# A change to a kernel

A Trainium2 kernel in raw Bass. Each change is traced through the code before it is run; then its result is given, and at the end why.

## The inputs

From the reference program:

~~~python
kernel_name = 'mk_conv_attn_hybrid_d4_conv_nchw512_r4_ca5826'
~~~

The reference program's inputs, by name, type and shape:

~~~text
x: float32 [4, 128, 16, 32]
L0_conv_w_qkv: float32 [128, 384]
L0_conv_b_qkv: float32 [384]
L0_conv_w_out: float32 [128, 128]
L0_conv_b_out: float32 [128]
L0_conv_gamma1: float32 [128]
L0_conv_beta1: float32 [128]
L0_conv_gamma2: float32 [128]
L0_conv_beta2: float32 [128]
L1_conv_Wq: float32 [192, 128]
L1_conv_Wk: float32 [192, 128]
L1_conv_Wv: float32 [128, 128]
L1_conv_Wout: float32 [128, 128]
L1_conv_bout: float32 [128]
L2_attn_in_proj_weight: float32 [384, 128]
L2_attn_in_proj_bias: float32 [384]
L2_attn_out_weight: float32 [128, 128]
L2_attn_out_bias: float32 [128]
L2_ffn_W1: float32 [512, 128]
L2_ffn_b1: float32 [512]
L2_ffn_W2: float32 [512, 512]
L2_ffn_b2: float32 [512]
L2_ffn_W3: float32 [128, 512]
L2_ffn_b3: float32 [128]
L3_attn_Wq: float32 [128, 128]
L3_attn_Wk: float32 [128, 128]
L3_attn_Wv: float32 [128, 128]
L3_attn_Wff1: float32 [128, 128]
L3_attn_bff1: float32 [128]
L3_attn_Wff2: float32 [128, 128]
L3_attn_bff2: float32 [128]
L3_ffn_gate_w: float32 [8, 128]
L3_ffn_base_w1: float32 [8, 256, 128]
L3_ffn_spline_w1: float32 [8, 256, 128, 8]
L3_ffn_scaler_w1: float32 [8, 256, 128]
L3_ffn_base_w2: float32 [8, 256, 128]
L3_ffn_spline_w2: float32 [8, 256, 128, 8]
L3_ffn_scaler_w2: float32 [8, 256, 128]
L3_ffn_base_w3: float32 [8, 128, 256]
L3_ffn_spline_w3: float32 [8, 128, 256, 8]
L3_ffn_scaler_w3: float32 [8, 128, 256]
~~~

## The kernel

This version passes the check below. Parts that the changes do not touch are left out, as marked.

~~~python
from contextlib import ExitStack
import numpy as np
import concourse.bass as bass
from concourse import mybir
F32 = mybir.dt.float32
BF16 = mybir.dt.bfloat16
F16 = mybir.dt.float16
ALU = mybir.AluOpType
ACT = mybir.ActivationFunctionType
AX = mybir.AxisListType
B = 4
C = 128
S = 512
# ... lines 14 to 19 left out
KH = HID // P
# ... lines 21 to 27 left out
STEPS = S - 1
DT = 1.0 / STEPS
# ... lines 30 to 32 left out
UN = 73
# ... lines 34 to 37 left out
class Signals:
    def __init__(self, nc, stage):
        self.nc, self.stage, self.sem, self.per, self.n = nc, stage, {}, {}, {}
    def add(self, **per):
        for name, k in per.items():
            self.sem[name] = self.nc.alloc_semaphore(name=f"{self.stage}_{name}")
            self.per[name], self.n[name] = k, 0
# ... lines 45 to 47 left out
    def seq(self, eng, ins, name, i=None):
        self.up(ins, name)
        self.wait(eng, name, self.n[name], i)
    def wait(self, eng, name, n, i=None):
        if i is None:
            if n > 0:
                eng.wait_ge(self.sem[name], n)
        elif self.per[name]:
            eng.wait_ge(self.sem[name], i * self.per[name] + n)
# ... lines 57 to 61 left out
    sg.up(pe.matmul(mean_ps, ones, src, start=True, stop=True), "ln_mean")
    sg.wait(pe, "ln_sq", k, i)
    sg.up(pe.matmul(var_ps, ones, sq, start=True, stop=True), "ln_var")
# ... lines 65 to 68 left out
    sg.up(act.activation(sd, var_ps, ACT.Sqrt, bias=eps), "ln_sd")
def layer_norm_dve(dve, sg, src, xc, sd, mean_ps, dst, k, i, gamma=None, beta=None):
# ... lines 71 to 79 left out
def inverse_root_act(act, sg, sd, var_ps, eps, var_sig, n, done):
    sg.wait(act, var_sig, n)
    sg.up(act.activation(sd, var_ps, ACT.Sqrt, bias=eps), done)
def global_attention(nc, t):
    UNITS, TASKS = HEADS * QT, 2 * B
    GROUPS = 4
    with ExitStack() as ctx:
        def sb(name, shape, dt=F32):
            return ctx.enter_context(nc.sbuf_tensor(name, shape, dt))
        def ps(name):
            return ctx.enter_context(nc.psum_tensor(name, [P, S], F32))
        sg = Signals(nc, "global")
        sg.add(ga_loads=0, ga_loads_sp=0, x_load=0, preset=0, zeros=0, zero_rows=0, ew_load=0, ew_scaled=0, ew_store=0,
               g_stats=0, g_mean=0, g_ps=0, g_means=0, g_dev=0, g_dev2=0, g_var_ps=0, g_sd=0, g_rsd=0, gx=0, small=0,
               n1_mean=0, n1_cent=0, n1_sq=0, n1_var=0, n1_sd=0, n1_rsd=0, n1_mul=0, xn=0,
               q_ps=0, k_ps=0, v_ps=0, qm=0, khat=0, vhat=0, a_ps=0, a_max=0, nm_ps=0, qhat=0, c_ps=0, prob=0, pv=0, o_copy=0,
               sum_ps=0, r_done=0, o_ps=0, o_norm=0, n2_mean=0, n2_cent=0, n2_sq=0, n2_var=0, n2_sd=0, n2_rsd=0, n2_mul=0, on=0,
               out_ps=0, x1_part=0, x1_done=0, x2_done=0, n3_mean=0, n3_cent=0, n3_sq=0, n3_var=0, n3_sd=0, n3_rsd=0, z_done=0)
# ... lines 98 to 104 left out
        rr, oT, on = sb("rr", [P, S]), sb("oT", [P, S]), sb("on", [P, S])
# ... lines 106 to 136 left out
        layer, batch = lambda n: n // B, lambda n: n % B
# ... lines 138 to 164 left out
        def project(n):
            l, b = layer(n), batch(n)
# ... lines 167 to 170 left out
        def _(pe):
# ... lines 172 to 186 left out
            def queries(n):
                x, wq, _, _, ready = project(n)
                sg.wait(pe, ready, batch(n) + 1)
                if n == 0:
                    sg.wait(pe, "n1_sd", B)
                else:
                    sg.wait(pe, "qhat", 2 * n - 2)
                    if n >= 3:
                        sg.wait(pe, "x1_part" if layer(n - 3) == 0 else "x2_done", batch(n - 3) + 1)
                if layer(n):
                    pe.matmul(pM[:], w1qe[:], emb[:], start=True, stop=False)
                sg.up(pe.matmul(pM[:], wq, x[:], start=not layer(n), stop=True), "q_ps")
            def keys(n):
                x, _, wk, _, _ = project(n)
                sg.wait(pe, "qm", 2 * n + 2)
                if layer(n):
                    pe.matmul(pM[:], w1ke[:], emb[:], start=True, stop=False)
                sg.up(pe.matmul(pM[:], wk, x[:], start=not layer(n), stop=True), "k_ps")
            def values(n):
                x, _, _, wv, _ = project(n)
                sg.wait(pe, "khat", 2 * n + 2)
                for j in range(QT):
                    o = pM[:, j * C:(j + 1) * C]
                    ins = pe.matmul(o, x[:, j * P:(j + 1) * P], wv, start=True, stop=bool(layer(n)))
                    if layer(n) == 0:
# ... lines 212 to 250 left out
            def finish(n, u):
                l, b = layer(n), batch(n)
# ... lines 253 to 319 left out
        def _(act):
# ... lines 321 to 330 left out
            def projected(n, name, dst, p):
                l, k = layer(n), 0 if name == "qm" else 2
# ... lines 333 to 360 left out
            for n in range(TASKS + 2):
                for u in range(UNITS):
                    if n >= 2:
                        if u == 1:
                            copy_o(n - 2, 1)
                        elif u == 13 and layer(n - 2) == 0:
                            sg.wait(act, "n2_cent", batch(n - 2) + 1)
                            sg.up(act.activation(sq[0][:], xc[0][:], ACT.Square), "n2_sq")
                        elif u == 16 and layer(n - 2) == 0:
# ... lines 370 to 388 left out
        def _(dve):
            def inverse(x, sig, n, done):
                sg.wait(dve, sig, n)
                sg.up(dve.reciprocal(x, x), done)
# ... lines 393 to 446 left out
            def finish(n, u):
                l, b = layer(n), batch(n)
# ... lines 449 to 468 left out
                    sg.up(dve.tensor_scalar(on[:], xc[0][:], cols[:, 5:6], cols[:, 6:7], ALU.mult, ALU.add), "on")
# ... lines 470 to 514 left out
def batch_attention(nc, t):
    with ExitStack() as ctx:
        def sb(name, shape, dt=F32):
            return ctx.enter_context(nc.sbuf_tensor(name, shape, dt))
        def ps(name):
            return ctx.enter_context(nc.psum_tensor(name, [P, S], F32))
        sg = Signals(nc, "batch")
        sg.add(ba_loads=0, zs_done=1, qkv_ps=B, qkv_done=B, ba_step=4 * B + 6, ba_shift=1, ba_exp=1, attn_done=B, ot_ps=1,
               ot_done=1, proj_ps=1, x3_done=1)
# ... lines 524 to 540 left out
                sg.up(sp.dma_start(dst, src), "ba_loads", 16)
        @block.tensor
        def _(pe):
            sg.wait(pe, "ba_loads", 16 * len(loads))
            with pe.Fori(0, QT) as i:
                sg.wait(pe, "zs_done", 1, i)
                for b in range(B):
                    if b >= 2:
                        sg.wait(pe, "qkv_done", b - 1, i)
                    pe.matmul(pq[b % 2][:, 0:3 * C], zs[:, b, :], w[:], start=True, stop=False)
                    sg.up(pe.matmul(pq[b % 2][:, 0:3 * C], one[:], brow[:], start=False, stop=True), "qkv_ps")
                for b in range(B):
                    sg.wait(pe, "attn_done", b + 1, i)
                    ins = pe.transpose(pt[:, b * P:(b + 1) * P], o[:, b, :], t.ident[:])
                sg.up(ins, "ot_ps")
                sg.wait(pe, "ot_done", 1, i)
                sg.up(pe.matmul(pp[:], wo[:], oT[:].rearrange("p b n -> p (b n)"), start=True, stop=True), "proj_ps")
        @block.scalar
        def _(act):
            with act.Fori(0, QT) as i:
                for b in range(B):
                    sg.wait(act, "qkv_ps", b + 1, i)
                    sg.up(act.activation(qkv[:, b, :], pq[b % 2][:, 0:3 * C], ACT.Copy), "qkv_done")
                sg.wait(act, "ba_shift", 1, i)
                sg.up(act.activation(sc[:], sc[:], ACT.Exp, scale=DH ** -0.5), "ba_exp")
                sg.wait(act, "ot_ps", 1, i)
                sg.up(act.activation(oT[:].rearrange("p b n -> p (b n)"), pt[:], ACT.Copy), "ot_done")
        @block.vector
        def _(dve):
            with dve.Fori(0, QT) as i:
                tile = lambda x: x[:, :, bass.ds(i * P, P)]
                sg.seq(dve, dve.tensor_scalar(zs[:], tile(t.z), 0.0, None, ALU.add), "zs_done", i)
                sg.wait(dve, "qkv_done", B, i)
                keys, values = qkv[:, :, C:2 * C], qkv[:, :, 2 * C:3 * C]
                cube = prod[:].rearrange("p (b c) -> p b c", b=B)
                for b in range(B):
                    query = qkv[:, b:b + 1, 0:C].to_broadcast([P, B, C])
                    sg.seq(dve, dve.tensor_tensor(cube, query, keys, ALU.mult), "ba_step", i)
                    sg.seq(dve, dve.tensor_reduce(sc[:, b].rearrange("p k h -> p (k h)"),
                                                  prod[:].rearrange("p (g d) -> p g d", d=DH), AX.X, ALU.add), "ba_step", i)
                bykey = sc[:].rearrange("p b k h -> p b h k")
                sg.seq(dve, dve.tensor_reduce(mx[:], bykey, AX.X, ALU.max), "ba_step", i)
                for b in range(B):
                    ins = dve.tensor_tensor(sc[:, b], sc[:, b], mx[:, b:b + 1, :].to_broadcast([P, B, HEADS]), ALU.subtract)
                    if b < B - 1:
                        sg.seq(dve, ins, "ba_step", i)
                sg.seq(dve, ins, "ba_shift", i)
                sg.wait(dve, "ba_exp", 1, i)
                sg.seq(dve, dve.tensor_reduce(rs[:], bykey, AX.X, ALU.add), "ba_step", i)
                sg.seq(dve, dve.reciprocal(rs[:], rs[:]), "ba_step", i)
                for b in range(B):
                    sg.seq(dve, dve.tensor_tensor(prod[:].rearrange("p (k h d) -> p k h d", k=B, h=HEADS),
                                                  values.rearrange("p k (h d) -> p k h d", d=DH),
                                                  sc[:, b].rearrange("p k (h o) -> p k h o", o=1).to_broadcast([P, B, HEADS, DH]),
                                                  ALU.mult), "ba_step", i)
                    sg.seq(dve, dve.tensor_reduce(o[:, b, :], prod[:].rearrange("p (k c) -> p c k", k=B), AX.X, ALU.add), "ba_step", i)
                    ob = o[:, b, :].rearrange("p (h d) -> p h d", d=DH)
                    sg.seq(dve, dve.tensor_tensor(ob, ob, rs[:, b, :].rearrange("p (h o) -> p h o", o=1).to_broadcast([P, HEADS, DH]),
                                                  ALU.mult), "attn_done", i)
                sg.wait(dve, "proj_ps", 1, i)
                sg.seq(dve, dve.scalar_tensor_tensor(out=tile(t.x3), in0=pp[:].rearrange("p (b n) -> p b n", b=B), scalar=bo[:, 0:1],
                                                     in1=tile(t.x2), op0=ALU.add, op1=ALU.add), "x3_done", i)
        for name in sg.per:
            if sg.per[name]:
                sg.check(name)
def flow(nc, t):
    NV = KH * B
    GROUPS = [(0, 1), (2, 3)]
    G = len(GROUPS)
    LIFT = 4096.0
    BLOCKS = [("h", 1, 1), ("h", 1, 2), ("h", 0, 2), ("h", 0, 1), ("h", 1, 0), ("l", 0, 3), ("h", 0, 0), ("l", 1, 0), ("l", 1, 1),
              ("l", 1, 2), ("l", 0, 0), ("h", 2, 0), ("h", 3, 1), ("l", 0, 1), ("h", 3, 0), ("h", 2, 1), ("l", 2, 0), ("l", 2, 1),
              ("l", 3, 0), ("l", 3, 1), ("l", 1, 3), ("l", 0, 2), ("l", 3, 2), ("h", 3, 2), ("h", 3, 3), ("l", 2, 3), ("l", 2, 2),
              ("h", 2, 2), ("l", 3, 3), ("h", 0, 3), ("h", 2, 3), ("h", 1, 3)]
    with ExitStack() as ctx:
        def sb(name, shape, dt=F32):
            return ctx.enter_context(nc.sbuf_tensor(name, shape, dt))
        sg = Signals(nc, "flow")
        sg.add(fl_loads=0, y_mm=0, y_step=0, y_act=0, w13_ps=0, w13_done=0, v_ps=0, prep=0, part=0, rest=0,
               ones_set=0, wm_ps=0, zeros=0, cleared=0, scales=0, large_set=0, k_ps=0, slope=0, states=0)
# ... lines 621 to 628 stand in the diff
        b1, b2, b3 = sb("b1", [P, KH]), sb("b2", [P, KH]), sb("b3", [P, 1])
        yc, ysq, ysd, y0, b3dt = sb("yc", [P, B]), sb("ysq", [P, B]), sb("ysd", [P, B]), sb("y0", [P, B]), sb("b3dt", [P, 1])
        wb3, hb = sb("wb3", [P, KH]), sb("hb", [P, NV])
        r, y1, b2s, zero = sb("r", [P, 4, NV]), sb("y1", [P, NV]), sb("b2s", [P, NV]), sb("zero", [P, B], F16)
        third, minus, twice, base = sb("third", [P, NV]), sb("minus", [P, NV]), sb("twice", [P, NV]), sb("base", [P, NV])
        wmax, wpow, winv, wdiag = sb("wmax", [P, 2]), sb("wpow", [2, 1]), sb("winv", [2, 1]), sb("wdiag", [2, 4])
        wscale, wup, unscale2, coefs = sb("wscale", [P, 2]), sb("wup", [P, 2]), sb("unscale2", [P, 1]), sb("coefs", [P, 3])
        wtop, large = sb("wtop", [P, 1]), sb("large", [P, 1], mybir.dt.int32)
        COEFS = [c * WLOW / WMAX for c in (DT / 2, DT, DT / 6)]
        H1, H2 = sb("H1", [P, NV, 3], F16), sb("H2", [P, NV, 3], F16)
        h1, h2 = sb("h1", [P, NV, 3]), sb("h2", [P, 4, NV, 3])
        L1, L2 = sb("L1", [P, NV, 3], F16), sb("L2", [P, NV, 3], F16)
        inner, outer, both = sb("inner", [P, NV]), sb("outer", [P, NV]), sb("both", [P, NV])
        hist = sb("hist_h", [P, KH, S, B])
        slope, Y, ones1 = sb("slope_d", [P, S, B]), sb("Y", [P, B, S]), sb("ones1", [P, S])
        raw = ExpertWeights(sb, "f")
        p1, p2 = (ctx.enter_context(nc.psum_tensor(n, [P, KH, S], F32)) for n in ("p1", "p2"))
        pw = [p1[:, n, :] for n in range(2)]
        py, pv = p2[:, 0, :], p2[:, 1, :]
        cols = lambda x, q: x[:, B * q[0]:B * q[-1] + B]
        mb = lambda x: x.rearrange("p (m b) -> p m b", b=B)
        flat = lambda x: x.rearrange("p n s -> p (n s)")
        sums = lambda x: x[:, :, 0:B]
        splits = [(w2f[:], lambda q: W2[:, q]), (w13f[:], lambda q: W13[:, q])]
        a = t.dram
        col = lambda ap: ap.rearrange("(p o) -> p o", o=1)
        loads = [(w1[:], a["ff_w1"]), (w3n[:], a["L2_ffn_W3"]), (w2f[:], a["ff_w2"]), (w3[:], a["ff_w3"]), (b1[:], a["ff_b1"]),
                 (b3[:], col(a["L2_ffn_b3"]))] + [(b2[:, m:m + 1], col(a["L2_ffn_b2"][P * m:P * m + P])) for m in range(KH)]
        block = ctx.enter_context(nc.Block())
        @block.sync
        def _(sp):
            for dst, src in loads:
                sg.up(sp.dma_start(dst, src), "fl_loads", 16)
            for e in range(STEPS // UN):
                raw.load(sp, t.dram, e, sg, "ew_load")
                sg.wait(sp, "ew_scaled", e + 1)
                raw.store(sp, t, e, sg, "ew_store")
                sg.wait(sp, "ew_store", 16 * ExpertWeights.STORES * (e + 1))
        @block.gpsimd
        def _(pool):
            sg.up(pool.memset(ones1[:], 1.0), "ones_set")
            sg.up(pool.memset(minus[:], -4.0 / 3.0), "ones_set")
            sg.up(pool.memset(hist[:, :, STEPS:S, :], 0.0), "ones_set")
            sg.up(pool.memset(zero[:], 0.0), "zeros")
            for x in (H1, H2):
                sg.up(pool.memset(x[:, :, 1], LIFT), "zeros")
                sg.up(pool.memset(x[:, :, 2], 0.0), "zeros")
            sg.up(pool.memset(h1[:, :, 1], 0.0), "zeros")
            sg.up(pool.memset(h1[:, :, 2], -1.0), "zeros")
            for e in range(4):
                sg.up(pool.memset(h2[:, e, :, 1], 0.0), "zeros")
# ... lines 680 to 710 stand in the diff
                terms = [(W[:, q, k, P * m:P * m + P], H[:, columns, 0]) for q in range(NP)] if part == "h" else [
                    (WD[:, k, P * m:P * m + P], L[:, columns, 1])]
                for n, (weights, x) in enumerate(terms):
                    ins = pe.matmul(out[:, m, 0:B], weights, x, start=False, stop=(left[m] == 0 and n == len(terms) - 1), skip_group_check=True)
                if owed and all(left[c] == 0 for c in owed[0]):
                    sg.up(ins, done)
                    owed.pop(0)
            assert not owed
        @block.tensor
        def _(pe):
            sg.wait(pe, "fl_loads", 16 * len(loads))
            sg.up(pe.matmul(py[:, 0:B], t.ones[:], t.x3[:, :, 0], start=True, stop=True), "y_mm")
            sg.wait(pe, "y_act", 1)
            sg.up(pe.matmul(py[:, 0:B], t.ones[:], ysq[:], start=True, stop=True), "y_mm")
            for k in range(KH):
                if k >= 2:
                    sg.wait(pe, "w13_done", k - 1)
                sg.up(pe.matmul(pw[k % 2], w3n[:, P * k:P * k + P], w1[:], start=True, stop=True), "w13_ps")
            sg.wait(pe, "y_step", 3)
            for m in range(KH):
                pe.matmul(pv[:, B * m:B * m + B], w1[:, P * m:P * m + P], y0[:], start=True, stop=True)
            for m in range(KH):
                ins = pe.matmul(pv[:, NV + m:NV + m + 1], w1[:, P * m:P * m + P], b3[:], start=True, stop=True)
            sg.up(ins, "v_ps")
            sg.wait(pe, "scales", 2)
            sg.up(pe.transpose(py[0:2, :P], wmax[:], t.ident[:]), "wm_ps")
            sg.wait(pe, "scales", 8)
            sg.up(pe.matmul(py[:, 0:4], t.ones[0:2, :], wdiag[:], start=True, stop=True), "wm_ps")
            sg.wait(pe, "rest", 2)
            sg.wait(pe, "zeros", 1)
            for x in (p1, p2):
                for m in range(KH):
# ... lines 743 to 754 stand in the diff
                if j >= 2:
                    sg.wait(pe, "slope", j - 1)
                for k in range(KH):
                    ins = pe.matmul(pw[j % 2], w3[:, k, :], hist[:, k, BLK * j:BLK * j + BLK, :].rearrange("p s b -> p (s b)"),
                                    start=(k == 0), stop=(k == KH - 1))
                sg.up(ins, "k_ps")
        @block.scalar
        def _(act):
            sg.wait(act, "y_step", 1)
            sg.up(act.activation(ysq[:], yc[:], ACT.Square), "y_act")
            sg.wait(act, "y_mm", 2)
            sg.up(act.activation(ysd[:], py[:, 0:B], ACT.Sqrt, bias=t.eps[:]), "y_act")
            for k in range(KH):
                sg.wait(act, "w13_ps", k + 1)
                sg.up(act.activation(w13f[:, k, :], pw[k % 2], ACT.Copy), "w13_done")
            sg.wait(act, "w13_done", KH)
            for q in range(NP):
                for n, (full, split) in enumerate(splits):
                    if q:
                        sg.wait(act, "rest", 2 * (q - 1) + n + 1)
                    elif n == 0:
                        sg.wait(act, "scales", 16)
                    sg.up(act.activation(split(q), full, ACT.Copy), "part")
            for n, (wd, whole) in enumerate(((W2D, W2), (W13D, W13))):
                sg.wait(act, "part", n + 1)
                sg.up(act.activation(wd[:], whole[:, 0], ACT.Copy, scale=1.0 / LIFT), "part")
# ... lines 781 to 798 stand in the diff
            is_large = act.value_load(large[0:1, 0:1], min_val=0, max_val=1)
            counted = dict(sg.n)
            with act.If(is_large == 0):
                steps(WLOW / WMAX, COEFS)
            sg.n.update(counted)
            with act.Else():
                steps(unscale2[:, 0:1], [coefs[:, n:n + 1] for n in range(3)])
        @block.vector
        def _(dve):
            sg.wait(dve, "y_mm", 1)
            sg.seq(dve, dve.tensor_tensor(yc[:], t.x3[:, :, 0], py[:, 0:B], ALU.subtract), "y_step")
            sg.wait(dve, "y_act", 2)
            sg.seq(dve, dve.reciprocal(ysd[:], ysd[:]), "y_step")
            sg.seq(dve, dve.tensor_tensor(y0[:], yc[:], ysd[:], ALU.mult), "y_step")
            sg.wait(dve, "v_ps", 1)
            wide = lambda x: x.rearrange("p (m o) -> p m o", o=1).to_broadcast([P, KH, B])
            sg.seq(dve, dve.tensor_copy(wb3[:], pv[:, NV:NV + KH]), "prep")
            sg.seq(dve, dve.tensor_scalar(b3dt[:], b3[:], DT, None, ALU.mult), "prep")
            sg.seq(dve, dve.tensor_tensor(mb(y1[:]), mb(pv[:, 0:NV]), wide(b1[:]), ALU.add), "prep")
            sg.seq(dve, dve.tensor_reduce(wmax[:, 0:1], w2f[:].rearrange("p k n -> p (k n)"), AX.X, ALU.max, apply_absolute_value=True), "scales")
            sg.wait(dve, "w13_done", KH)
            sg.seq(dve, dve.tensor_reduce(wmax[:, 1:2], w13f[:].rearrange("p k n -> p (k n)"), AX.X, ALU.max, apply_absolute_value=True), "scales")
            sg.wait(dve, "wm_ps", 1)
            sg.seq(dve, dve.tensor_reduce(wpow[:], py[0:2, 0:P], AX.X, ALU.max), "scales")
            sg.seq(dve, dve.tensor_scalar(wpow[:], wpow[:], WLOW, None, ALU.max), "scales")
            bits = lambda x: x.bitcast(mybir.dt.int32)
            sg.seq(dve, dve.tensor_scalar(bits(wpow[:]), bits(wpow[:]), 255 << 23, None, ALU.bitwise_and), "scales")
            sg.seq(dve, dve.tensor_scalar(bits(winv[:]), bits(wpow[:]), -1, 254 << 23, ALU.mult, ALU.add), "scales")
            for n, x in enumerate((wpow, winv)):
                sg.seq(dve, dve.tensor_scalar(wdiag[:, 2 * n:2 * n + 2], t.ident[0:2, 0:2], x[:, 0:1], None, ALU.mult), "scales")
            sg.wait(dve, "wm_ps", 2)
            sg.seq(dve, dve.tensor_reduce(wtop[:], py[:, 0:2], AX.X, ALU.max), "prep")
            sg.seq(dve, dve.tensor_scalar(large[:], wtop[:], WLOW / C, None, ALU.is_gt), "large_set")
            sg.seq(dve, dve.tensor_scalar(wscale[:], py[:, 2:4], C * WMAX, None, ALU.mult), "scales")
            sg.seq(dve, dve.tensor_scalar(wup[:], py[:, 2:4], C * WMAX, None, ALU.mult), "scales")
            sg.seq(dve, dve.tensor_scalar(unscale2[:], py[:, 0:1], C / WMAX, None, ALU.mult), "scales")
            for n, c in enumerate((DT / 2, DT, DT / 6)):
                sg.seq(dve, dve.tensor_scalar(coefs[:, n:n + 1], py[:, 1:2], C / WMAX * c, None, ALU.mult), "scales")
            sg.seq(dve, dve.tensor_scalar(mb(hb[:]), wide(wb3[:]), wup[:, 1:2], None, ALU.mult), "prep")
            sg.seq(dve, dve.tensor_scalar(mb(b2s[:]), wide(b2[:]), wup[:, 0:1], None, ALU.mult), "prep")
            for x, n in ((w2f[:], 0), (w13f[:], 1)):
                sg.seq(dve, dve.tensor_scalar(x, x, wscale[:, n:n + 1], None, ALU.mult), "scales")
            for q in range(NP - 1):
                for n, (full, split) in enumerate(splits):
                    sg.wait(dve, "part", 2 * q + n + 1)
# ... lines 844 to 868 stand in the diff
                            if w == 4:
                                dve.wait_ge(sg.sem["ew_load"], i * (16 * ExpertWeights.LOADS) + 16 * ExpertWeights.LOADS)
                            ins = raw.scale_half(dve, (w - 4) // 2, w % 2)
# ... lines 872 to 878 stand in the diff
                sg.wait(dve, "k_ps", j + 1)
                sg.seq(dve, dve.tensor_scalar(slope[:, BLK * j:BLK * j + BLK, :].rearrange("p s b -> p (s b)"), pw[j % 2],
                                              DT / 6, b3dt[:, 0:1], ALU.mult, ALU.add), "slope")
            sg.seq(dve, dve.tensor_copy(Y[:, :, 0], y0[:]), "states")
            for b in range(B):
                sg.seq(dve, dve.tensor_tensor_scan(Y[:, b, 1:S], ones1[:, 0:STEPS], slope[:, 0:STEPS, b], y0[:, b:b + 1],
                                                   ALU.mult, ALU.add), "states")
            sg.seq(dve, dve.tensor_tensor(t.x4[:], t.x3[:], Y[:], ALU.add), "states")
        for name in sg.per:
            if sg.per[name]:
                sg.check(name)
class ExpertWeights:
    LOADS, STORES, PARTS = 9, 2, 3 * NB + 2
    def __init__(self, sb, n):
        self.first, self.second = sb(f"raw12_{n}", [P, 2, NF, FF]), sb(f"raw3_{n}", [P, 2, NF, C])
        self.s12, self.s3 = sb(f"raw_s12_{n}", [P, 2, FF]), sb(f"raw_s3_{n}", [P, 2, C])
    def load(self, eng, dram, e, sg, loaded):
        first, second = self.first, self.second
        whole = lambda n: dram[n][e]
        halves = lambda n: whole(n).rearrange("p (k x) -> p k x", k=2)
        for w in range(2):
            sg.up(eng.dma_start(first[:, w, 0:NB, :].rearrange("p c o -> p (c o)"), whole(f"spline{w + 1}")), loaded, 16)
            sg.up(eng.dma_start(first[:, w, NB, :], whole(f"base{w + 1}")), loaded, 16)
            sg.up(eng.dma_start(self.s12[:, w, :], whole(f"scaler{w + 1}")), loaded, 16)
        sg.up(eng.dma_start(second[:, :, 0:NB, :].rearrange("p k c o -> p k (c o)"), halves("spline3")), loaded, 16)
        sg.up(eng.dma_start(second[:, :, NB, :], halves("base3")), loaded, 16)
        sg.up(eng.dma_start(self.s3[:], halves("scaler3")), loaded, 16)
    def scale(self, dve, n):
        first, second = self.first, self.second
        if n < 2 * NB:
            x = first[:, n % 2, n // 2, :]
            return dve.tensor_tensor(x, x, self.s12[:, n % 2, :], ALU.mult)
        if n < 3 * NB:
            x = second[:, :, n - 2 * NB, :]
            return dve.tensor_tensor(x, x, self.s3[:], ALU.mult)
        x = (first if n == 3 * NB else second)[:, :, NB, :]
        return dve.tensor_scalar(x, x, 0.5, None, ALU.mult)
    def scale_half(self, dve, n, k):
        first, second = self.first, self.second
        if n < 2 * NB:
            x = first[:, n % 2, n // 2, C * k:C * k + C]
            return dve.tensor_tensor(x, x, self.s12[:, n % 2, C * k:C * k + C], ALU.mult)
        if n < 3 * NB:
            x = second[:, k, n - 2 * NB, :]
            return dve.tensor_tensor(x, x, self.s3[:, k, :], ALU.mult)
        x = (first if n == 3 * NB else second)[:, k, NB, :]
        return dve.tensor_scalar(x, x, 0.5, None, ALU.mult)
    def store(self, eng, t, e, sg, stored):
        whole = lambda x: x[e]
        sg.up(eng.dma_start(whole(t.w12_scaled), self.first[:].rearrange("p w c o -> p (w c o)")), stored, 16)
        sg.up(eng.dma_start(whole(t.w3_scaled), self.second[:].rearrange("p k c o -> p (k c o)")), stored, 16)
def window_attention(nc, t):
    with ExitStack() as ctx:
        def sb(name, shape, dt=F32):
            return ctx.enter_context(nc.sbuf_tensor(name, shape, dt))
        def ps(name):
            return ctx.enter_context(nc.psum_tensor(name, [P, S], F32))
        R = DIL
        sg = Signals(nc, "window")
        sg.add(wa_loads=0, vzero=0, xb_done=1, dve_step=3, ln_mean=2, ln_var=2, ln_sq=2, ln_sd=2, ln_cent=2, ln_out=2,
               wq_ps=1, wk_ps=1, wv_ps=1, wq_done=1, wk_done=1, wv_done=1, wqm=HEADS, wscore=HEADS, wmask=HEADS, wmax=2 * HEADS,
               wprob=HEADS, wpadw=HEADS, wsum=3 * HEADS, wnorm=HEADS, wtrans=HEADS, wcopy=HEADS, wpv=HEADS, wo_done=1,
               f_ps=1, f_done=1, g_ps=1, g_done=1, x5_done=1, logit_ps=1, wa_end=3)
        xb, z, xc, sq, sd = (sb("w" + n, [P, S]) for n in ("xb", "z", "xc", "sq", "sd"))
        qT, kT, xa, f, g, x5, z5 = (sb("w" + n, [P, S]) for n in ("qT", "kT", "xa", "f", "g", "x5", "z5"))
        qm = [sb(f"wqm{n}", [P, S]) for n in range(2)]
        V = sb("wV", [P, R, HEADS * VW])
        sc = [sb(f"wsc{n}", [P, R, P]) for n in range(2)]
        PT = [sb(f"wPT{n}", [P, R, P]) for n in range(2)]
        m, padw, rs = ([sb(f"w{name}{n}", [P, R]) for n in range(2)] for name in ("m", "padw", "rs"))
        w = {n: sb("wa_" + n, [P, C]) for n in ("q", "k", "v", "f1", "f2")}
        bias, gate, band, pads = sb("wa_bias", [P, 2]), sb("wa_gate", [P, NE]), sb("wa_band", [P, P]), sb("wa_pads", [P, 2])
        pS, pT, pM = [ps("wpS0"), ps("wpS1")], [ps("wpT0"), ps("wpT1")], [ps(f"wpM{n}") for n in range(3)]
        pO = ps("wpO")
        a = t.dram
        col = lambda ap: ap.rearrange("(p o) -> p o", o=1)
        loads = [(w["q"][:], a["L3_attn_Wq"]), (w["k"][:], a["L3_attn_Wk"]), (w["v"][:], a["L3_attn_Wv"]), (w["f1"][:], a["L3_attn_Wff1"]),
                 (w["f2"][:], a["L3_attn_Wff2"]), (bias[:, 0:1], col(a["L3_attn_bff1"])), (bias[:, 1:2], col(a["L3_attn_bff2"])),
                 (gate[:], a["gate_t"]), (band[:], a["c_band"]), (pads[:], a["c_pads"])]
        res = lambda x, r: x[:, r:S:R]
# ... lines 959 to 1101 left out
def experts(nc, t, out_dram):
# ... lines 1103 to 1107 left out
    with ExitStack() as ctx:
        def sb(name, shape, dt=F32):
            return ctx.enter_context(nc.sbuf_tensor("e_" + name, shape, dt))
        def ps(name):
            return ctx.enter_context(nc.psum_tensor("e_" + name, [P, S], F32))
        sg = Signals(nc, "experts")
# ... lines 1114 to 1117 left out
        sem = sg.sem
# ... lines 1119 to 1357 left out
        def _(dve):
            done = [0]
            def step(ins):
                ins.then_inc(sem["route"], 1)
                done[0] += 1
                dve.wait_ge(sem["route"], done[0])
            wide = lambda x: x.rearrange("p (n o) -> p n o", o=1).to_broadcast([P, NT, NE])
            step(dve.tensor_reduce(gmx[:], lg, AX.X, ALU.max))
            step(dve.tensor_tensor(rank[:], lg, wide(gmx[:]), ALU.subtract))
            dve.wait_ge(sem["route_exp"], 1)
            step(dve.memset(rank[:], 0.0))
            for j in range(NE):
                one = lg[:, :, j:j + 1]
                step(dve.tensor_tensor(tmp[:, :, 0:j + 1], one.to_broadcast([P, NT, j + 1]), lg[:, :, 0:j + 1], ALU.is_gt))
                if j + 1 < NE:
                    step(dve.tensor_tensor(tmp[:, :, j + 1:NE], one.to_broadcast([P, NT, NE - 1 - j]), lg[:, :, j + 1:NE], ALU.is_ge))
                step(dve.tensor_tensor(rank[:], rank[:], tmp[:], ALU.add))
            step(dve.tensor_scalar(tmp[:], rank[:], 2.0, None, ALU.is_lt))
            dve.sem_inc(sem["picked"], 1)
            for j in range(2):
                step(dve.tensor_scalar(pick[:, j], rank[:], float(j), None, ALU.is_equal))
            step(dve.tensor_tensor(gt[:], gt[:], tmp[:], ALU.mult))
            step(dve.tensor_reduce(gmx[:], gt[:], AX.X, ALU.add))
            step(dve.reciprocal(gmx[:], gmx[:]))
            step(dve.tensor_tensor(gt[:], gt[:], wide(gmx[:]), ALU.mult))
            for j in range(2):
                step(dve.tensor_tensor(run[0][:], gt[:], pick[:, j], ALU.mult))
                step(dve.tensor_reduce(gate[:, j], run[0][:], AX.X, ALU.add))
            dve.wait_ge(sem["counted_ps"], 1)
            step(dve.tensor_scalar(cnt[:], pt[:, NT * NE:2 * NT * NE].rearrange("p (n e) -> p n e", e=NE), float(C), None, ALU.mult))
            step(dve.tensor_copy(run[0][:], cnt[:]))
            src = 0
            for by in (1, 2, 4, 8):
                dve.tensor_copy(run[1 - src][:, 0:by], run[src][:, 0:by])
                step(dve.tensor_tensor(run[1 - src][:, by:NT], run[src][:, by:NT], run[src][:, 0:NT - by], ALU.add))
                src = 1 - src
            total = run[src][:, NT - 1, :]
            step(dve.tensor_tensor(over[:], total.rearrange("p (e o) -> p e o", o=1).to_broadcast([P, NE, 8]),
                                   steps[:, 0:8].rearrange("p (o j) -> p o j", o=1).to_broadcast([P, NE, 8]), ALU.is_gt))
            step(dve.tensor_reduce(tiles_of[:], over[:], AX.X, ALU.add))
            step(dve.tensor_copy(ends[0][:], tiles_of[:]))
            at = 0
            for by in (1, 2, 4):
                dve.tensor_copy(ends[1 - at][:, 0:by], ends[at][:, 0:by])
                step(dve.tensor_tensor(ends[1 - at][:, by:NE], ends[at][:, by:NE], ends[at][:, 0:NE - by], ALU.add))
                at = 1 - at
            begins = ends[1 - at]
            step(dve.tensor_tensor(begins[:], ends[at][:], tiles_of[:], ALU.subtract))
            step(dve.tensor_tensor(later[:], begins[:].rearrange("p (o e) -> p o e", o=1).to_broadcast([P, NT_E, NE]),
                                   steps[:, 8:8 + NT_E].rearrange("p (n o) -> p n o", o=1).to_broadcast([P, NT_E, NE]), ALU.is_le))
            step(dve.tensor_reduce(expert_f[:], later[:], AX.X, ALU.add))
            step(dve.tensor_scalar(expert[:], expert_f[:], -1.0, None, ALU.add))
            step(dve.tensor_tensor(run[src][:], run[src][:], cnt[:], ALU.subtract))
            step(dve.scalar_tensor_tensor(out=run[src][:], in0=begins[:].rearrange("p (o e) -> p o e", o=1).to_broadcast([P, NT, NE]),
                                          scalar=float(TILE), in1=run[src][:], op0=ALU.mult, op1=ALU.add))
            step(dve.tensor_tensor(run[src][:], run[src][:], pt[:, 0:NT * NE].rearrange("p (n e) -> p n e", e=NE), ALU.add))
            for j in range(2):
                step(dve.tensor_tensor(run[1 - src][:], run[src][:], pick[:, j], ALU.mult))
                step(dve.tensor_reduce(slot_f[:, j], run[1 - src][:], AX.X, ALU.add))
            step(dve.tensor_copy(slots[:], slot_f[:].rearrange("p j n -> p (j n)")))
# ... lines 1418 to 1485 left out
            for n in range(NT):
                dve.wait_ge(sem[f"gathered{n // QT}"], 16 * 2 * QT)
                dve.tensor_scalar(mix[:, n, :], rows[0][:, n, :], gate[:, 0, n:n + 1], None, ALU.mult).then_inc(sem["route"], 1)
                done[0] += 1
                dve.wait_ge(sem["route"], done[0])
# ... lines 1491 to 1496 left out
def shape_constants():
    f = np.float32
    head = np.arange(C) // DH
    nf, nt, H, W = 16, 16, 16, 32
    ln = np.log2(np.maximum(np.arange(0, H * nf, dtype=f), f(1)))
    ln[0] = -2.0
    ln = (ln.reshape(H, nf).T * np.arange(1, nf + 1, dtype=f)[:, None]).astype(f)
    freq = np.stack([np.cos(ln), np.sin(ln)], axis=1).reshape(2 * nf, H)
    k = np.arange(0, nt, dtype=f) + f(0.5)
    xs = np.arange(0, nt * W, dtype=f).reshape(W, nt).T
    theta = (k[:, None] * xs / f(W * nt) * f(6.283185307179586)).astype(f)
    time = np.stack([np.cos(theta), np.sin(theta)], axis=1).reshape(2 * nt, W)
    emb = np.concatenate([np.repeat(freq, W, axis=1), np.tile(time, (1, H))], axis=0)
# ... lines 1510 to 1532 left out
def conv_attn_hybrid(nc, dram, out_dram):
    t = Stage()
    t.dram = dram
    with ExitStack() as ctx:
        def sb(name, shape):
            return ctx.enter_context(nc.sbuf_tensor(name, shape, F32))
# ... lines 1539 to 1550 left out
def laid_out(x):
# ... lines 1552 to 1561 left out
    for n in (1, 2):
        a[f"spline{n}"] = x[f"L3_ffn_spline_w{n}"].transpose(0, 2, 3, 1).reshape(NE, P, -1)
        a[f"base{n}"] = x[f"L3_ffn_base_w{n}"].transpose(0, 2, 1)
        a[f"scaler{n}"] = x[f"L3_ffn_scaler_w{n}"].transpose(0, 2, 1)
    for n in ("spline", "base", "scaler"):
# ... lines 1567 to 1582 left out
~~~

## The check

Each version is built for the chip and then run in the instruction-level simulator with its race detector on. The run must end, and the outputs must be finite and agree with the reference within bounds. A version can fail by a data race, a semaphore race, a deadlock, NaN or inf, wrong values, a read of memory that it has not written, or a refusal by the build. The simulator fills memory that was never written with NaN and refuses most reads of bytes that still belong to an earlier tile. The race detector takes semaphore waits and drains, with what follows from them, as order. Queue order serves between TensorE's matmuls and transposes, except in the row-tile case below; on another engine it does not order a compute instruction's write after an earlier compute instruction's read, whatever the distance. It also counts as data races, when nothing orders them, two engines on one PSUM bank and 32-partition quadrant, reads included; two matmuls from different row tiles of one tiling mode into one bank and quadrant; and two Pool instructions in which different Q7 cores both read or both write the same 16 partitions, the cores being counted from each operand's start partition. A wait on an engine's compute instruction covers its earlier compute instructions. Most reads of SBUF or PSUM bytes last written under another tensor's name are refused, padding included.

## Change 1, to the kernel above

~~~diff
--- before.py
+++ after.py
@@ -621,8 +621,11 @@
         sg.add(ew_load=0, ew_scaled=1, ew_store=0)
         step = dict(u1=4 * G, h1=8 * G, lo1=4 * G, u2=4 * G, h2=8 * G, lo2=4 * G, copied=4, seed1=4, seed2=4, base=6, hsum=3, hist=1)
         sg.add(**{name: UN * k for name, k in step.items()})
-        def wait(eng, name, n, w, i):
-            sg.wait(eng, name, w * step[name] + n, i)
+        sg.add(ready=0, turned=0)
+        def wait(eng, name, n, w):
+            sg.wait(eng, name, w * step[name] + n)
+        def turn(eng):
+            eng.wait_ge(sg.sem["ready"], 2)
         w1, w3n, w2f, w13f, w3 = sb("w1", [P, HID]), sb("w3n", [P, HID]), sb("w2f", [P, KH, HID]), sb("w13f", [P, KH, HID]), sb("w3", [P, KH, C])
         W2, W13 = sb("W2", [P, NP, KH, HID], F16), sb("W13", [P, NP, KH, HID], F16)
         W2D, W13D = sb("W2D", [P, KH, HID], F16), sb("W13D", [P, KH, HID], F16)
@@ -680,31 +683,38 @@
                 sg.up(pool.memset(h2[:, e, :, 2], -1.0), "zeros")
             sg.wait(pool, "ones_set", 3)
             with pool.Fori(0, STEPS // UN) as i:
+                turn(pool)
                 for w in range(UN):
-                    wait(pool, "copied", 1, w, i)
-                    sg.seq(pool, pool.tensor_tensor(third[:], r[:, 3, :], minus[:], ALU.mult), "base", i)
-                    sg.seq(pool, pool.tensor_tensor(third[:], third[:], r[:, 3, :], ALU.add), "base", i)
-                    sg.seq(pool, pool.tensor_tensor(third[:], third[:], hb[:], ALU.add), "base", i)
-                    wait(pool, "copied", 3, w, i)
-                    sg.seq(pool, pool.tensor_tensor(twice[:], r[:, 1, :], r[:, 1, :], ALU.add), "base", i)
-                    sg.seq(pool, pool.tensor_tensor(twice[:], twice[:], r[:, 0, :], ALU.add), "base", i)
+                    wait(pool, "copied", 1, w)
+                    sg.seq(pool, pool.tensor_tensor(third[:], r[:, 3, :], minus[:], ALU.mult), "base")
+                    sg.seq(pool, pool.tensor_tensor(third[:], third[:], r[:, 3, :], ALU.add), "base")
+                    sg.seq(pool, pool.tensor_tensor(third[:], third[:], hb[:], ALU.add), "base")
+                    wait(pool, "copied", 3, w)
+                    sg.seq(pool, pool.tensor_tensor(twice[:], r[:, 1, :], r[:, 1, :], ALU.add), "base")
+                    sg.seq(pool, pool.tensor_tensor(twice[:], twice[:], r[:, 0, :], ALU.add), "base")
                     sg.up(pool.tensor_tensor(base[:], twice[:], third[:], ALU.add), "base")
-                    wait(pool, "h2", 6 * G, w, i)
-                    sg.seq(pool, pool.tensor_tensor(inner[:], h2[:, 1, :, 0], h2[:, 2, :, 0], ALU.add), "hsum", i)
-                    wait(pool, "h2", 8 * G, w, i)
-                    sg.seq(pool, pool.tensor_tensor(outer[:], h2[:, 0, :, 0], h2[:, 3, :, 0], ALU.add), "hsum", i)
-                    sg.seq(pool, pool.tensor_tensor(both[:], inner[:], outer[:], ALU.add), "hsum", i)
+                    wait(pool, "h2", 6 * G, w)
+                    sg.seq(pool, pool.tensor_tensor(inner[:], h2[:, 1, :, 0], h2[:, 2, :, 0], ALU.add), "hsum")
+                    wait(pool, "h2", 8 * G, w)
+                    sg.seq(pool, pool.tensor_tensor(outer[:], h2[:, 0, :, 0], h2[:, 3, :, 0], ALU.add), "hsum")
+                    sg.seq(pool, pool.tensor_tensor(both[:], inner[:], outer[:], ALU.add), "hsum")
                     sg.up(pool.tensor_tensor(hist[:, :, bass.ds(UN * i + w, 1), :].rearrange("p m o b -> p m (o b)"), mb(both[:]),
                                              mb(inner[:]), ALU.add), "hist")
-        def product(pe, i, w, e, out, W, WD, H, L, high, low, done):
+                for name in step:
+                    pool.wait_ge(sg.sem[name], UN * step[name])
+                for name in [*step, "ready"]:
+                    pool.sem_clear(sg.sem[name])
+                pool.drain().then_inc(sg.sem["ready"], 2)
+                pool.drain().then_inc(sg.sem["turned"], 1)
+        def product(pe, w, e, out, W, WD, H, L, high, low, done):
             left, owed, high_in, low_in = [2 * KH] * KH, list(GROUPS), 0, 0
             for part, k, m in BLOCKS:
                 group = next(n for n, q in enumerate(GROUPS) if k in q) + 1
                 if part == "h" and group > high_in:
-                    wait(pe, high, 2 * (G * e + group) - 1, w, i)
+                    wait(pe, high, 2 * (G * e + group) - 1, w)
                     high_in = group
                 if part == "l" and group > low_in:
-                    wait(pe, low, G * e + group, w, i)
+                    wait(pe, low, G * e + group, w)
                     low_in = group
                 left[m] -= 1
                 columns = slice(B * k, B * k + B)
@@ -743,12 +753,12 @@
                     ins = pe.matmul(x[:, m, 0:B], W2[:, 0, m, 0:P], zero[:], start=True, stop=True)
                 sg.up(ins, "cleared")
             with pe.Fori(0, STEPS // UN) as i:
+                turn(pe)
                 for w in range(UN):
                     for e in range(4):
-                        product(pe, i, w, e, p2, W2, W2D, H1, L1, "h1", "lo1", "u2")
-                        product(pe, i, w, e, p1, W13, W13D, H2, L2, "h2", "lo2", "u1")
-            pe.wait_ge(sg.sem["hist"], STEPS)
-            pe.wait_ge(sg.sem["lo2"], STEPS * step["lo2"])
+                        product(pe, w, e, p2, W2, W2D, H1, L1, "h1", "lo1", "u2")
+                        product(pe, w, e, p1, W13, W13D, H2, L2, "h2", "lo2", "u1")
+            pe.wait_ge(sg.sem["turned"], STEPS // UN)
             sg.wait(pe, "ones_set", 3)
             BLK = S // 4
             for j in range(4):
@@ -781,18 +791,19 @@
             sg.wait(act, "zeros", 5 + 2 + 8)
             def steps(scale, factor):
                 with act.Fori(0, STEPS // UN) as i:
+                    turn(act)
                     for w in range(UN):
                         for e, c in enumerate((2, 0, 0, 1)):
-                            wait(act, "seed2", e + 1, w, i)
+                            wait(act, "seed2", e, w)
                             for n, q in enumerate(GROUPS):
-                                wait(act, "u1", G * e + n + 1, w, i)
+                                wait(act, "u1", G * (e - 1) + n + 1, w)
                                 for x in (H1, h1):
                                     sg.up(act.activation(mb(cols(x[:, :, 0], q)), sums(p1[:, q[0]:q[-1] + 1]), ACT.Tanh, scale=factor[c]), "h1")
                             if e == 0:
-                                wait(act, "hsum", 0, w, i)
-                            wait(act, "seed1", e + 1, w, i)
+                                wait(act, "hsum", 0, w)
+                            wait(act, "seed1", e + 1, w)
                             for n, q in enumerate(GROUPS):
-                                wait(act, "u2", G * e + n + 1, w, i)
+                                wait(act, "u2", G * e + n + 1, w)
                                 for x in (H2[:, :, 0], h2[:, e, :, 0]):
                                     sg.up(act.activation(mb(cols(x, q)), sums(p2[:, q[0]:q[-1] + 1]), ACT.Tanh, scale=scale), "h2")
             sg.wait(act, "large_set", 1)
@@ -844,25 +855,25 @@
                     sg.seq(dve, dve.tensor_tensor(full, full, split(q), ALU.subtract), "rest")
             sg.wait(dve, "part", 2 * NP)
             sg.wait(dve, "cleared", 2)
-            dve.tensor_scalar(sums(p1), mb(y1[:]), wup[:, 1:2], 6.0 / DT, ALU.mult, ALU.mult).then_inc(sg.sem["u1"], G)
-            dve.tensor_copy(sums(p2), mb(b2s[:])).then_inc(sg.sem["seed2"], 1)
-            dve.wait_ge(sg.sem["u1"], G)
+            dve.tensor_scalar(sums(p1), mb(y1[:]), wup[:, 1:2], 6.0 / DT, ALU.mult, ALU.mult).then_inc(sg.sem["ready"], 1)
+            dve.tensor_copy(sums(p2), mb(b2s[:])).then_inc(sg.sem["ready"], 1)
             sg.wait(dve, "zeros", 5 + 2 + 8)
-            def low(H, h, L, layer, e, n, w, i):
-                wait(dve, f"h{layer}", 2 * (G * e + n + 1), w, i)
+            def low(H, h, L, layer, e, n, w):
+                wait(dve, f"h{layer}", 2 * (G * e + n + 1), w)
                 sg.up(dve.tensor_tensor_scan(flat(cols(L, GROUPS[n])), flat(cols(H, GROUPS[n])), flat(cols(h, GROUPS[n])), -1.0, ALU.mult, ALU.add), f"lo{layer}")
             with dve.Fori(0, STEPS // UN) as i:
+                turn(dve)
                 for w in range(UN):
                     for e in range(4):
                         for n in range(G):
-                            low(H1, h1, L1, 1, e, n, w, i)
+                            low(H1, h1, L1, 1, e, n, w)
                         before = r[:, (e + 3) % 4, :]
                         sg.up(dve.tensor_copy(mb(before), sums(p1)), "copied")
-                        wait(dve, "copied", e + 1, w, i)
+                        wait(dve, "copied", e + 1, w)
                         if e < 3:
                             seed = dve.scalar_tensor_tensor(out=sums(p1), in0=mb(r[:, 3, :]), scalar=(1.0 / 3.0, 1.0 / 3.0, 1.0 / 6.0)[e], in1=mb(hb[:]), op0=ALU.mult, op1=ALU.add)
                         else:
-                            wait(dve, "base", 6, w, i)
+                            wait(dve, "base", 6, w)
                             seed = dve.scalar_tensor_tensor(out=sums(p1), in0=mb(r[:, 2, :]), scalar=2.0, in1=mb(base[:]), op0=ALU.mult, op1=ALU.add)
                         sg.up(seed, "seed1")
                         if e == 1 and 4 <= w < 4 + 2 * ExpertWeights.PARTS:
@@ -872,7 +883,7 @@
                             if w == 3 + 2 * ExpertWeights.PARTS:
                                 sg.up(ins, "ew_scaled")
                         for n in range(G):
-                            low(H2, h2[:, e], L2, 2, e, n, w, i)
+                            low(H2, h2[:, e], L2, 2, e, n, w)
                         sg.up(dve.tensor_copy(sums(p2), mb(b2s[:])), "seed2")
             BLK = S // 4
             for j in range(4):
~~~

### Trace

1. Hunks in diff order.
 - Setup: `wait` loses `i`. Semaphores `ready` and `turned` are added, as is `turn(eng)`, which waits for `ready` >= 2.
 - Pool: `turn(pool)` opens each trip and the counts become trip-local. At the trip's end Pool waits for every `step` semaphore, clears them and `ready`, then drains with `ready` +2 and `turned` +1.
 - PE: `turn(pe)`, trip-local waits, and a final wait on `turned`.
 - ACT: `turn(act)`. The `seed2` threshold goes from e+1 to e, and `u1` goes from G*e+n+1 to G*(e-1)+n+1.
 - DVE: the two initial seeds of p1 and p2 now increment `ready` instead of `u1` and `seed2`. `turn(dve)` opens each trip.

2. Sizes: `STEPS` is 511 and `UN` is 73, so there are 7 trips. G = 2. Per step u1 = 8, h1 = 16, lo1 = 8, u2 = 8, h2 = 16, lo2 = 8, seed1 = seed2 = copied = 4, base = 6, hsum = 3, hist = 1. Full trip values are u1 584, h1 1168, h2 1168, lo2 584 and seed2 292.

3. Is the start sound? `ready` receives 1 after the p1 seed and 1 after the p2 seed, both from DVE. A wait for 2 needs both increments, so ACT's first read of p1 follows the p1 write. For w=0, e=0, `wait(act, "seed2", 0, 0)` has threshold 0, and `sg.wait` skips it by `if n > 0`. The `u1` thresholds are -1 and 0, also skipped. `turn(act)` is what orders this first read, and it does so in trip 0.

4. Are the shifted thresholds right within a trip? At w=0, e=1, ACT waits seed2 >= 1 and u1 >= 1, 2. DVE's first loop seed2 and the two u1 groups of e=0 provide those. At w=36, e=0, it waits seed2 >= 144 and u1 >= 287, 288, which are 36*8-1 and 36*8. At w=72, e=3, it waits seed2 >= 291 and u1 >= 581, 582. These match what the preceding products leave. Removing the initial counts is balanced.

5. Do the builder's counts still agree? The initial increments use `.then_inc` directly, before and after the change. The `sg.up` and `sg.seq` calls inside the loop are as many as before. Pool `seq` with i=None waits for n, for instance base 1, 2, 3, up to 438 in step 72, so trip-local values are fine once the semaphore starts from 0. The names `ready` and `turned` have per = 0 and are not checked. Whether `sem_clear` and `drain` on Pool build as written is not shown by the printed lines; nothing there speaks against them.

6. Does `turn` hold an engine back between trips? `ready` becomes 2 before trip 0. The only line that lowers it is Pool's `pool.sem_clear(sg.sem["ready"])`, after Pool has waited for u1 584, lo2 584, seed2 292 and hist 73. Until then `ready` stays 2. An engine that ends its part of trip 0 earlier meets `turn` with `ready` still 2 and goes straight through. Nothing in `turn` depends on i, and each engine has its own `Fori`; no barrier between engines is printed.

7. Run ACT over that edge. The last ACT work of trip 0 is w=72, e=3, n=1: two h2 activations, bringing h2 to 1168. The next instruction is trip 1's `turn(act)`: `ready` is 2, so it passes. Then w=0, e=0: seed2 threshold 0, no wait; u1 thresholds -1 and 0, no wait. ACT issues `act.activation(mb(cols(x[:, :, 0], q)), sums(p1[...]), ACT.Tanh, ...)`, a read of p1.

8. What is PE doing at that moment? Its last product is `product(pe, 72, 3, p1, W13, W13D, H2, L2, "h2", "lo2", "u1")`. It waits h2 >= 2*(2*3+1)-1 + 72*16 = 1165 for group 1 and 1167 for group 2, and lo2 583 and 584. The group-2 matmuls start only after h2 1167, and the low ones only after DVE's scan, which waits h2 >= 1168. So these writes into p1 are still to come, or running, when ACT reads the same p1 columns. ACT's trip-1 read has no wait on u1 583 or 584, and PE has no wait on that read. The matmul writes and the ScalarE read touch the same banks and quadrants with no order. The Trainium skill's PSUM page says such a pair collides, even when the engines touch different columns. In the old code ACT's wait was `i*584 + ...` on u1, which closed this edge.

9. Could an earlier wait give the order after all? ACT's last waits are seed2 291, u1 582, seed1 292, and u2 583 and 584. None comes after PE's e=3 p1 product. The increments of u2 are on p2 matmuls that precede that product. Pool's drain does order it, but only for an engine that sees `ready` after the clear, and ACT saw the old 2. The race is therefore open wherever ACT meets `turn(act)` on the old 2.

10. PE has the same fault. After the last u1 it passes `turn(pe)` and meets `wait(pe, "h1", 1, 0)` with h1 still 1168 or more, so it begins p2 matmuls. DVE's last `sg.up(dve.tensor_copy(sums(p2), mb(b2s[:])), "seed2")` has no order against them, a second PSUM race.

11. Semaphore side: trip 1's ACT activations raise h1 above 1168 before Pool's `sem_clear`. The clear then loses those increments, and it is not ordered with the trip-1 waits on `ready` and h1. That is a semaphore race, and the lost counts could also end in a deadlock. Both come after Pool reaches its clear.

12. The tail: `pe.wait_ge(sg.sem["turned"], 7)` covers hist through Pool's own wait and drain. This part would be sound on its own.

13. Weighing: the failure begins at the edge from trip 0 to trip 1. The first event in time is ACT reading p1 against PE's last product into p1, before Pool clears anything. The unordered clear of `ready` follows and is the close rival in how the fault may be named. The forecast is a data race on PSUM, with a semaphore race next.

Verdict before the run: it fails with a data race (chance of passing: 3 in 100).

### Result

The version failed with a semaphore race.

~~~text
SemaphoreRace: Activation (I-36717) waits for semaphore $134 flow_ready >= 2 but is not ordered after Pool (I-6236) (cleared it to 0), which can make it false again: on hardware the wait may pass before that, after it, or never.
~~~

## Trying a fix

Steps 6 and 11 found this: Activation's (I-36717) wait for `flow_ready` ($134) >= 2 is `turn(act)`, and Pool's (I-6236) zeroing is the unordered clear. The repair is an uncleared, rising `ready` whose threshold depends on `i`, so all four `turn` calls await the preceding clear.

~~~diff
--- before.py
+++ after.py
@@ -625,6 +625,6 @@
         def wait(eng, name, n, w):
             sg.wait(eng, name, w * step[name] + n)
-        def turn(eng):
-            eng.wait_ge(sg.sem["ready"], 2)
+        def turn(eng, i):
+            eng.wait_ge(sg.sem["ready"], i * 1 + 2)
         w1, w3n, w2f, w13f, w3 = sb("w1", [P, HID]), sb("w3n", [P, HID]), sb("w2f", [P, KH, HID]), sb("w13f", [P, KH, HID]), sb("w3", [P, KH, C])
         W2, W13 = sb("W2", [P, NP, KH, HID], F16), sb("W13", [P, NP, KH, HID], F16)
@@ -684,5 +684,5 @@
             sg.wait(pool, "ones_set", 3)
             with pool.Fori(0, STEPS // UN) as i:
-                turn(pool)
+                turn(pool, i)
                 for w in range(UN):
                     wait(pool, "copied", 1, w)
@@ -703,7 +703,7 @@
                 for name in step:
                     pool.wait_ge(sg.sem[name], UN * step[name])
-                for name in [*step, "ready"]:
+                for name in step:
                     pool.sem_clear(sg.sem[name])
-                pool.drain().then_inc(sg.sem["ready"], 2)
+                pool.drain().then_inc(sg.sem["ready"], 1)
                 pool.drain().then_inc(sg.sem["turned"], 1)
         def product(pe, w, e, out, W, WD, H, L, high, low, done):
@@ -754,5 +754,5 @@
                 sg.up(ins, "cleared")
             with pe.Fori(0, STEPS // UN) as i:
-                turn(pe)
+                turn(pe, i)
                 for w in range(UN):
                     for e in range(4):
@@ -792,5 +792,5 @@
             def steps(scale, factor):
                 with act.Fori(0, STEPS // UN) as i:
-                    turn(act)
+                    turn(act, i)
                     for w in range(UN):
                         for e, c in enumerate((2, 0, 0, 1)):
@@ -863,5 +863,5 @@
                 sg.up(dve.tensor_tensor_scan(flat(cols(L, GROUPS[n])), flat(cols(H, GROUPS[n])), flat(cols(h, GROUPS[n])), -1.0, ALU.mult, ALU.add), f"lo{layer}")
             with dve.Fori(0, STEPS // UN) as i:
-                turn(dve)
+                turn(dve, i)
                 for w in range(UN):
                     for e in range(4):
~~~

Trip i now needs two seed increments plus i Pool increments. Each Pool increment follows the full counts, the clears and a drain, so no engine enters early. Every engine's last step wait precedes an increment that Pool counts, so the clears should be ordered after all waits; the PSUM races of steps 8 and 10 close too. The remaining risk is the detector's treatment of the step clears or a fault at a left-out line. Chance of passing: 85 in 100.

The patched version passed the check.

The pass bears out the uncleared, rising `ready`, of which all the hunks are parts; the patched version was not run on a chip. It cures the fault and gives up only the clearing of `ready`; step counts stay trip-local. The forecast's "Every engine's last step wait precedes an increment that Pool counts" fails for Pool itself: its closing waits precede the clears by program order. No other printed place needs mending.

## Why change 1 failed

A wait must be ordered against a clear that can make it false; the message states this rule. ACT's waits before its next `turn(act)` (`seed2` 291, `u1` 582, `seed1` 292, `u2` 583 and 584) say nothing of Pool's clear, so that wait may pass on the old 2 or on Pool's later +2. Before the change no counter was cleared, and thresholds such as `i*584 + ...` on `u1` kept the trips apart.

A chip would be harmed: the code lets ACT and PE enter a trip on stale counts, their increments can be wiped, and the Trainium skill's PSUM page gives wrong data for two engines on one bank and quadrant.

The trace in hindsight. Steps 6 and 11 hold the real cause. Step 13 went wrong in the ranking. It assumed that the p1 overlap is met before "Pool clears anything", and step 11 placed the semaphore fault after that. But each stale entry starts with the wait itself: in ACT's code `turn(act)` stands before the p1 read, so the unordered wait and clear are the root and the p1 race their consequence. That order was visible in `turn(act)` followed by the activations, though the printed text does not fix which of two reports a checker gives first.

Step 5 has a small slip: the sixth `base` increment of a step is `sg.up`, so the last `seq` wait is 437, not 438. Step 8 is wrong that all low matmuls follow a scan that waits for `h2` >= 1168: the group-1 ones need `lo2` 583, whose scan waits for `h2` >= 1166, and the group-2 ones need the scan at 1168. The overlap that it describes stands all the same.

The PSUM races of steps 8 and 10 follow from the code but were not reported. In the patched version the next trip's `turn` needs the increment that Pool gives after it has seen the full trip counts, so both are closed.

To carry over. When a loop gate is a semaphore that one engine clears and raises again, check that the clear follows every engine's wait of this trip and precedes every engine's wait of the next. If it does not, take the gate's own semaphore race as the root of the data races that it lets through, and leave open which of them is reported first where the printed text does not fix it.
